# A change to a kernel

A Trainium2 kernel in Tile for eight cores. Each change is traced through the code before it is run; then its result is given, and at the end why.

## The reference

~~~python
import numpy as np
import jax
import jax.numpy as jnp
def _softmax(x, axis=-1):
    return jax.nn.softmax(x, axis=axis)
def _gelu(x):
    return jax.nn.gelu(x, approximate=True)
def _silu(x):
    return jax.nn.silu(x)
def _sigmoid(x):
    return jax.nn.sigmoid(x)
def _layernorm(x, axis=-1, eps=1e-05):
    m = jnp.mean(x, axis=axis, keepdims=True)
    v = jnp.var(x, axis=axis, keepdims=True)
    return (x - m) / jnp.sqrt(v + eps)
def _scatter_add(tgt, idx, src, axis=0):
    return tgt.at[idx].add(src)
def _segment_sum(src, seg, n):
    return jax.ops.segment_sum(src, seg, n)
kernel_name = 'mk_macaron_d1_jaxref_r8_df00b2'
def setup_float32(seed: int=0):
    np.random.seed(seed)
    _w = jnp.asarray
    def _L0_attn_setup():
        import jax, jax.numpy as jnp
        import numpy as np
        D_MODEL = 128
        key = jax.random.key(0)
        k1, k2, k3, k4 = jax.random.split(key, 4)
        B, T, D, E = (8, 256, 128, 128)
        x = jax.random.normal(k1, (B, T, D), dtype=jnp.float32)
        Wq = jax.random.normal(k2, (D, E), dtype=jnp.float32) * (1.0 / np.sqrt(D))
        Wk = jax.random.normal(k3, (D, E), dtype=jnp.float32) * (1.0 / np.sqrt(D))
        Wv = jax.random.normal(k4, (D, E), dtype=jnp.float32) * (1.0 / np.sqrt(D))
        return {'x': x, 'Wq': Wq, 'Wk': Wk, 'Wv': Wv}
    _L0_attn_in = _L0_attn_setup()
    def _L0_ffn_setup():
        import jax, jax.numpy as jnp
        import numpy as np
        B, S, H, NH, E, F = (4, 128, 128, 16, 8, 512)
        D = H // NH
        EPS = 1e-05
        def _layernorm(x, g, b):
            mu = jnp.mean(x, axis=-1, keepdims=True)
            var = jnp.var(x, axis=-1, keepdims=True)
            return (x - mu) * jax.lax.rsqrt(var + EPS) * g + b
        key = jax.random.key(0)
        ks = jax.random.split(key, 16)
        s = 0.02
        return {'x': jax.random.normal(ks[0], (B, S, H), jnp.float32), 'ln1_g': jnp.ones((H,), jnp.float32), 'ln1_b': jnp.zeros((H,), jnp.float32), 'ln2_g': jnp.ones((H,), jnp.float32), 'ln2_b': jnp.zeros((H,), jnp.float32), 'wq': jax.random.normal(ks[1], (H, H), jnp.float32) * s, 'bq': jnp.zeros((H,), jnp.float32), 'wk': jax.random.normal(ks[2], (H, H), jnp.float32) * s, 'bk': jnp.zeros((H,), jnp.float32), 'wv': jax.random.normal(ks[3], (H, H), jnp.float32) * s, 'bv': jnp.zeros((H,), jnp.float32), 'wo': jax.random.normal(ks[4], (H, H), jnp.float32) * s, 'bo': jnp.zeros((H,), jnp.float32), 'gate_w': jax.random.normal(ks[5], (H, E), jnp.float32) * s, 'gate_b': jnp.zeros((E,), jnp.float32), 'w1': jax.random.normal(ks[6], (E, H, F), jnp.float32) * s, 'b1': jnp.zeros((E, F), jnp.float32), 'w2': jax.random.normal(ks[7], (E, F, H), jnp.float32) * s, 'b2': jnp.zeros((E, H), jnp.float32)}
    _L0_ffn_in = _L0_ffn_setup()
    _d = {'L0_attn_x': _L0_attn_in['x'], 'L0_attn_Wq': _L0_attn_in['Wq'], 'L0_attn_Wk': _L0_attn_in['Wk'], 'L0_attn_Wv': _L0_attn_in['Wv'], 'L0_ffn_ln1_g': _L0_ffn_in['ln1_g'], 'L0_ffn_ln1_b': _L0_ffn_in['ln1_b'], 'L0_ffn_ln2_g': _L0_ffn_in['ln2_g'], 'L0_ffn_ln2_b': _L0_ffn_in['ln2_b'], 'L0_ffn_wq': _L0_ffn_in['wq'], 'L0_ffn_bq': _L0_ffn_in['bq'], 'L0_ffn_wk': _L0_ffn_in['wk'], 'L0_ffn_bk': _L0_ffn_in['bk'], 'L0_ffn_wv': _L0_ffn_in['wv'], 'L0_ffn_bv': _L0_ffn_in['bv'], 'L0_ffn_wo': _L0_ffn_in['wo'], 'L0_ffn_bo': _L0_ffn_in['bo'], 'L0_ffn_gate_w': _L0_ffn_in['gate_w'], 'L0_ffn_gate_b': _L0_ffn_in['gate_b'], 'L0_ffn_w1': _L0_ffn_in['w1'], 'L0_ffn_b1': _L0_ffn_in['b1'], 'L0_ffn_w2': _L0_ffn_in['w2'], 'L0_ffn_b2': _L0_ffn_in['b2']}
    _x0 = _d['L0_attn_x']
    _d['L0_attn_x'] = jax.random.normal(jax.random.fold_in(jax.random.key(0), 1), (4, 512, 128), dtype=_x0.dtype)
    del _x0
    return _d
def reference_float32(L0_attn_x, L0_attn_Wq, L0_attn_Wk, L0_attn_Wv, L0_ffn_ln1_g, L0_ffn_ln1_b, L0_ffn_ln2_g, L0_ffn_ln2_b, L0_ffn_wq, L0_ffn_bq, L0_ffn_wk, L0_ffn_bk, L0_ffn_wv, L0_ffn_bv, L0_ffn_wo, L0_ffn_bo, L0_ffn_gate_w, L0_ffn_gate_b, L0_ffn_w1, L0_ffn_b1, L0_ffn_w2, L0_ffn_b2):
    def _L0_attn_ref(x, Wq, Wk, Wv):
        import jax, jax.numpy as jnp
        import numpy as np
        D_MODEL = 128
        T = x.shape[1]
        Q = x @ Wq
        K = x @ Wk
        V = x @ Wv
        scale = 1.0 / jnp.sqrt(jnp.asarray(D_MODEL, dtype=x.dtype))
        w = jnp.einsum('bte,bse->bts', Q, K) * scale
        causal = jnp.tril(jnp.ones((T, T), dtype=bool))
        w = jnp.where(causal, w, -jnp.inf)
        w = jax.nn.softmax(w, axis=-1)
        return w @ V
    def _L0_ffn_ref(x, ln1_g, ln1_b, ln2_g, ln2_b, wq, bq, wk, bk, wv, bv, wo, bo, gate_w, gate_b, w1, b1, w2, b2):
        import jax, jax.numpy as jnp
        import numpy as np
        B, S, H, NH, E, F = (4, 128, 128, 16, 8, 512)
        D = H // NH
        EPS = 1e-05
        def _layernorm(x, g, b):
            mu = jnp.mean(x, axis=-1, keepdims=True)
            var = jnp.var(x, axis=-1, keepdims=True)
            return (x - mu) * jax.lax.rsqrt(var + EPS) * g + b
        b, s, h = x.shape
        hn = _layernorm(x, ln1_g, ln1_b)
        q = (hn @ wq + bq).reshape(b, s, NH, D).transpose(0, 2, 1, 3)
        k = (hn @ wk + bk).reshape(b, s, NH, D).transpose(0, 2, 1, 3)
        v = (hn @ wv + bv).reshape(b, s, NH, D).transpose(0, 2, 1, 3)
        scores = jnp.einsum('bhqd,bhkd->bhqk', q, k) / jnp.sqrt(jnp.float32(D))
        attn = jax.nn.softmax(scores, axis=-1)
        o = jnp.einsum('bhqk,bhkd->bhqd', attn, v)
        o = o.transpose(0, 2, 1, 3).reshape(b, s, h)
        x = x + (o @ wo + bo)
        hn2 = _layernorm(x, ln2_g, ln2_b).reshape(-1, h)
        logits = hn2 @ gate_w + gate_b
        idx = jnp.argmax(logits, axis=-1)
        mid = jax.nn.relu(jnp.einsum('th,ehf->etf', hn2, w1) + b1[:, None, :])
        y = jnp.einsum('etf,efh->eth', mid, w2) + b2[:, None, :]
        moe = y[idx, jnp.arange(hn2.shape[0])]
        return x + moe.reshape(b, s, h)
    x = L0_attn_x
    x = x + 0.5 * _L0_ffn_ref(_layernorm(x, axis=-1), L0_ffn_ln1_g, L0_ffn_ln1_b, L0_ffn_ln2_g, L0_ffn_ln2_b, L0_ffn_wq, L0_ffn_bq, L0_ffn_wk, L0_ffn_bk, L0_ffn_wv, L0_ffn_bv, L0_ffn_wo, L0_ffn_bo, L0_ffn_gate_w, L0_ffn_gate_b, L0_ffn_w1, L0_ffn_b1, L0_ffn_w2, L0_ffn_b2)
    x = x + _L0_attn_ref(_layernorm(x, axis=-1), L0_attn_Wq, L0_attn_Wk, L0_attn_Wv)
    x = x + 0.5 * _L0_ffn_ref(_layernorm(x, axis=-1), L0_ffn_ln1_g, L0_ffn_ln1_b, L0_ffn_ln2_g, L0_ffn_ln2_b, L0_ffn_wq, L0_ffn_bq, L0_ffn_wk, L0_ffn_bk, L0_ffn_wv, L0_ffn_bv, L0_ffn_wo, L0_ffn_bo, L0_ffn_gate_w, L0_ffn_gate_b, L0_ffn_w1, L0_ffn_b1, L0_ffn_w2, L0_ffn_b2)
    return x
_drawn_inputs = setup_float32
def setup_float32(seed=0):
    import zlib
    import numpy as np
    out = dict(_drawn_inputs(seed))
    spreads = {'L0_ffn_ln1_g': (1.0, 0.6),
     'L0_ffn_ln1_b': (0.0, 0.8),
     'L0_ffn_ln2_g': (1.0, 0.2),
     'L0_ffn_ln2_b': (0.0, 0.403),
     'L0_ffn_bq': (0.0, 0.8),
     'L0_ffn_bk': (0.0, 0.8),
     'L0_ffn_bv': (0.0, 0.442),
     'L0_ffn_bo': (0.0, 0.1),
     'L0_ffn_gate_b': (0.0, 0.1),
     'L0_ffn_b1': (0.0, 0.45),
     'L0_ffn_b2': (0.0, 0.1)}
    factors = {'L0_ffn_wq': 8.0, 'L0_ffn_wk': 8.0, 'L0_ffn_wv': 7.476, 'L0_ffn_wo': 3.194}
    for name, (base, spread) in spreads.items():
        noise = np.random.default_rng([zlib.crc32(name.encode()), seed]).standard_normal(out[name].shape)
        drawn = base * np.exp(spread * noise) if base else spread * noise
        out[name] = jnp.asarray(drawn.astype(out[name].dtype))
    for name, factor in factors.items():
        out[name] = (out[name] * factor).astype(out[name].dtype)
    return out
def setup_inputs():
    return {k: jnp.asarray(v).astype(jnp.bfloat16) for k, v in setup_float32(0).items()}
def reference(**inputs):
    out = reference_float32(**{k: v.astype(jnp.float32) for k, v in inputs.items()})
    return jax.tree.map(lambda v: v.astype(jnp.bfloat16), out)
~~~

## The kernel

This version passes the check below.

~~~python
import math
import concourse.bass as bass
from concourse import mybir
from concourse.libnrt import (
    TRN2_NUM_CORES_PER_NODE as NODE,
    PhysicalAddress,
    get_dma_mask_from_physical,
    logical_to_physical_core_id,
)
from concourse.kernels.custom_comms.operand import DstId, remote_transfer
F32 = mybir.dt.float32
F16 = mybir.dt.float16
BF = mybir.dt.bfloat16
I32 = mybir.dt.int32
U32 = mybir.dt.uint32
A = mybir.ActivationFunctionType
O = mybir.AluOpType
X = mybir.AxisListType.X
EPS = 1e-5
SH = 0.25
NEG = -30000.0
C1 = 35.0
RMAX, RMIN = 1e30, 1e-30
TINY = 1e-37
ISQ8 = 1.0 / math.sqrt(8.0)
ISQ128 = 1.0 / math.sqrt(128.0)
NE = 8
def input_shard_spec():
    return {}
def _arms(tc, engines):
    for arm in tc.SwitchCoreId(engines, n=2 * NODE):
        yield arm, arm.logical % 8
def _send(cc, arm, rank, sem, src, dst, n_eng):
    base = arm.logical - arm.logical % 8
    pd = logical_to_physical_core_id(base + rank, arm.node_id_4, trn_type="TRN2")
    m = get_dma_mask_from_physical(arm.pa.phys, pd)
    es = [e for e in range(16) if m >> e & 1][:n_eng]
    assert len(es) == n_eng
    pa = PhysicalAddress.from_phys(pd)
    cc.remote_dma_fused(
        [
            remote_transfer(
                dst_ids=[DstId(rid=pa.rid, pnc=pa.pnc)],
                dma_engine_mask=sum(1 << e for e in es),
                remote_sem=sem.sem,
                src=src,
                dst=dst,
            )
        ]
    )
QC = [0, 2]
PH = [[0, 1], [2, 3]]
class Kern:
    def __init__(self, tc, ins, out, cp, wp, ps_s, ps_m, ps_v):
        self.tc, self.nc, self.ins, self.out = tc, tc.nc, ins, out
        self.cp, self.wp, self.ps_s, self.ps_m, self.ps_v = cp, wp, ps_s, ps_m, ps_v
    def mps(self, shape, dt=F32):
        return self.ps_m.tile(shape, dt, tag="m", name="m")
    def load(self):
        nc, tc, cp, ins = self.nc, self.tc, self.cp, self.ins
        p = lambda n: ins["L0_ffn_" + n]
        w = {n: cp.tile([128, 128], BF, name=n) for n in ("wk", "wq", "wv", "wo", "Wq", "Wk", "Wv")}
        self.w = w
        self.vb = cp.tile([128, 8], BF, name="vb")
        self.gw = cp.tile([128, 8], BF, name="gw")
        self.row = cp.tile([1, 128 + 8], BF, name="row")
        o = 0
        self.b1b = [cp.tile([128, 2048], BF, name=f"b1b{i}") for i in range(2)]
        self.b2n = cp.tile([8, 128], BF, name="b2n")
        self.bor, o = self.row[:, o : o + 128], o + 128
        self.gbr = self.row[:, o : o + 8]
        self.w1 = [cp.tile([128, 4, 512], BF, name=f"w1{i}") for i in range(2)]
        self.w2 = cp.tile([128, 8, 4, 128], BF, name="w2")
        one = lambda ap: ap.rearrange("(o n) -> o n", o=1)
        col = lambda eng, i, n: eng.dma_start(out=self.vb[:, i : i + 1], in_=p(n)[:].rearrange("(p o) -> p o", o=1))
        self.xb = [cp.tile([128, 128], BF, name=f"xb{i}") for i in range(4)]
        xd = ins["L0_attn_x"]
        S, C, G = nc.sync, nc.scalar, nc.gpsimd
        col(C, 0, "ln1_g")
        col(C, 1, "ln1_b")
        col(C, 4, "bq")
        nc.scalar.preload_act_table_set("natural_log_exp_and_others")
        for arm, r in _arms(tc, [mybir.EngineType.SP]):
            h = r & 1
            for i, b in enumerate((h, 1 - h, 2 + h, 3 - h)):
                S.dma_start(out=self.xb[i][:], in_=xd[r // 2, b * 128 : b * 128 + 128, :])
        for n in ("wq", "wk", "wv"):
            S.dma_start(out=w[n][:], in_=p(n)[:, :])
        col(S, 2, "ln2_g")
        col(S, 3, "ln2_b")
        for i in range(2):
            S.dma_start(out=self.w1[i][:], in_=p("w1")[4 * i : 4 * i + 4, :, :].rearrange("e h f -> h e f"))
            S.dma_start(out=self.b1b[i][:], in_=one(p("b1")[4 * i : 4 * i + 4, :].flatten()).to_broadcast([128, 2048]))
        S.dma_start(out=w["wo"][:], in_=p("wo")[:, :])
        col(S, 5, "bv")
        S.dma_start(out=self.bor, in_=one(p("bo")[:]))
        S.dma_start(out=self.gw[:], in_=p("gate_w")[:, :])
        S.dma_start(out=self.gbr, in_=one(p("gate_b")[:]))
        S.dma_start(out=self.w2[:], in_=p("w2")[:, :, :].rearrange("e (p c) h -> p e c h", c=4))
        S.dma_start(out=self.b2n[:], in_=p("b2")[:, :])
        for n in ("Wq", "Wk", "Wv"):
            S.dma_start(out=w[n][:], in_=ins["L0_attn_" + n][:, :])
    def consts(self):
        nc, tc, cp = self.nc, self.tc, self.cp
        G, V = nc.gpsimd, nc.vector
        self.warm = cp.tile([128, 512], F16, name="warm")
        V.memset(self.warm[:], 0.0)
        self.eps = cp.tile([128, 2], F32, name="epst")
        V.memset(self.eps[:, 0:1], EPS)
        V.memset(self.eps[:, 1:2], EPS * EPS)
        self.mc1 = cp.tile([128, 1], F32, name="mc1")
        V.memset(self.mc1[:], -C1)
        self.mh2 = cp.tile([128, 4], F32, name="mh2")
        V.memset(self.mh2[:], -0.5)
        self.one1 = cp.tile([1, 128], F16, name="one1")
        V.memset(self.one1[:], 1.0)
        self.onesh = cp.tile([1, 128], F16, name="onesh")
        V.memset(self.onesh[:], 1.0 / (128.0 * SH))
        self.R = cp.tile([128, 68], F32, name="R")
        V.memset(self.R[:], 1.0)
        self.vaug = [[cp.tile([128, 8, 2, 9], F16, name=f"vaug{f}{c}") for c in range(4)] for f in range(2)]
        self.vaug2 = [cp.tile([128, 129], F16, name=f"vaug2{c}") for c in range(4)]
        for c in range(4):
            V.memset(self.vaug[0][c][:], 1.0)
        self.ident = cp.tile([128, 128], F16, name="ident")
        G.memset(self.ident[:], 1.0)
        G.affine_select(out=self.ident[:], in_=self.ident[:], compare_op=O.is_equal, fill=0.0, base=0, pattern=[[-1, 128]], channel_multiplier=1)
        mk = cp.tile([128, 4, 4], F32, name="mk")
        G.memset(mk[:], ISQ8)
        G.affine_select(out=mk[:], in_=mk[:], compare_op=O.is_ge, fill=0.0, base=0, pattern=[[-8, 4], [-32, 4]], channel_multiplier=1)
        G.affine_select(out=mk[:], in_=mk[:], compare_op=O.is_ge, fill=0.0, base=7, pattern=[[8, 4], [32, 4]], channel_multiplier=-1)
        self.mj = cp.tile([128, 4], F32, name="mj")
        self.vec = cp.tile([128, 6], F32, name="vec")
        self.g1, self.b1, self.g2, self.b2, self.bq, self.bv = (self.vec[:, i : i + 1] for i in range(6))
        V.tensor_reduce(self.mj[:], mk[:], axis=X, op=O.add)
    def consts1(self):
        G = self.nc.gpsimd
        G.tensor_copy(self.vec[:, 0:2], self.vb[:, 0:2])
        G.tensor_copy(self.vec[:, 4:5], self.vb[:, 4:5])
    def consts2(self):
        nc, tc, cp = self.nc, self.tc, self.cp
        G, V = nc.gpsimd, nc.vector
        G.tensor_copy(self.vec[:, 2:4], self.vb[:, 2:4])
        self.identb = cp.tile([128, 128], BF, name="identb")
        G.tensor_copy(self.identb[:], self.ident[:])
        self.iot = cp.tile([128, 8], F32, name="iot")
        G.iota(self.iot[:], pattern=[[1, 8]], base=0, channel_multiplier=0, allow_small_or_imprecise_dtypes=True)
        self.mask0 = cp.tile([128, 2, 2, 128], F16, name="mask0")
        G.memset(self.mask0[:], 0.0)
        for i in range(2):
            G.affine_select(out=self.mask0[:, i, i, :], in_=self.mask0[:, i, i, :], compare_op=O.is_ge, fill=NEG, base=0, pattern=[[1, 128]], channel_multiplier=-1)
        for arm, r in _arms(tc, [mybir.EngineType.Pool]):
            h = r & 1
            G.memset(self.mask0[:, 0, 1, :], NEG if h else 0.0)
            G.memset(self.mask0[:, 1, 0, :], 0.0 if h else NEG)
        for c in range(4):
            G.memset(self.vaug2[c][:], 1.0)
            G.memset(self.vaug[1][c][:], 1.0)
    def warm_up(self, k):
        for i in range(k):
            n = 2 if i == k - 1 else 1
            self.nc.tensor.matmul(self.V[:, 0:n, :], lhsT=self.warm[:, 0:128], rhs=self.warm[:, 0 : n * 160], start=True, stop=True, skip_group_check=True)
    def prep_attn2(self):
        nc, cp = self.nc, self.cp
        t = self.mps([128, 2, 128], BF)
        nc.tensor.transpose(t[:, 0, :], self.w["Wq"][:], self.identb[:])
        nc.tensor.transpose(t[:, 1, :], self.w["Wk"][:], self.identb[:])
        wt = cp.tile([128, 2, 128], BF, name="wqkT")
        nc.vector.tensor_copy(wt[:], t[:])
        a = self.mps([128, 128])
        nc.tensor.matmul(a[:], lhsT=wt[:, 0, :], rhs=wt[:, 1, :], start=True, stop=True)
        self.A2 = cp.tile([128, 128], F16, name="A2")
        nc.vector.tensor_scalar(self.A2[:], a[:], ISQ128, None, op0=O.mult)
    def prep_out(self):
        nc, cp = self.nc, self.cp
        b = self.mps([1, 128])
        nc.tensor.matmul(b[:], lhsT=self.vb[:, 5:6], rhs=self.w["wo"][:], start=True, stop=False)
        nc.tensor.matmul(b[:], lhsT=self.one1[:, 0:1], rhs=self.bor, start=False, stop=True)
        self.bo2 = cp.tile([1, 128], F16, name="bo2")
        nc.vector.tensor_copy(self.bo2[:], b[:])
    def prep_moe(self):
        nc, cp = self.nc, self.cp
        d = cp.tile([128, 1], F32, name="dcol")
        nc.gpsimd.tensor_scalar(d[:], self.b2, 1.0 / SH, None, op0=O.mult)
        nc.gpsimd.tensor_tensor(d[:], d[:], self.g2, op=O.subtract)
        nc.gpsimd.tensor_scalar(d[:], d[:], 1.0 / 128.0, None, op0=O.mult)
        D = cp.tile([128, 128], F16, name="Dm")
        nc.gpsimd.tensor_scalar(D[:], self.ident[:], self.g2, d[:], op0=O.mult, op1=O.add)
        self.W1 = [cp.tile([128, 512], F16, name=f"W1s{e}") for e in range(8)]
        self.GW = cp.tile([128, 8], F16, name="GWs")
        for e in range(8):
            c = self.mps([128, 512])
            nc.tensor.matmul(c[:], lhsT=D[:], rhs=self.w1[e // 4][:, e % 4, :], start=True, stop=True)
            nc.vector.scalar_tensor_tensor(self.W1[e][:], self.b1b[e // 4][:, e % 4 * 512 : e % 4 * 512 + 512], 1.0 / (128.0 * SH), c[:], op0=O.mult, op1=O.add)
            yield
        g = self.mps([128, 8])
        nc.tensor.matmul(g[:], lhsT=D[:], rhs=self.gw[:], start=True, stop=False)
        nc.tensor.matmul(g[:], lhsT=self.onesh[:], rhs=self.gbr, start=False, stop=True)
        nc.vector.tensor_copy(self.GW[:], g[:])
        self.prep_attn2()
        self.prep_out()
        yield
    def stats(self, mv, src, n=128):
        nc = self.nc
        st = self.wp.tile([128, 6], F32, tag="st", name="st", bufs=6)
        nc.vector.bn_stats(st[0:n], src)
        nc.vector.bn_aggr(mv, st[0:n])
    def rstd(self, out, var, n=128, k=1, double=False, act=True):
        nc = self.nc
        l = self.wp.tile([128, 4], F32, tag="ln", name="ln", bufs=8)[0:n, 0:k]
        if act:
            bias = self.eps[0:n, 1:2] if double else self.eps[0:n, 0:1]
            nc.scalar.activation(l, var, A.Ln, scale=1.0 + EPS if double else 1.0, bias=bias)
            nc.scalar.activation(out, l, A.Exp, scale=-0.5)
        else:
            if double:
                nc.vector.tensor_scalar(l, var, 1.0 + EPS, EPS * EPS, op0=O.mult, op1=O.add)
            else:
                nc.vector.tensor_scalar(l, var, EPS, None, op0=O.add)
            nc.gpsimd.tensor_tensor(out, l, self.mh2[0:n, 0:k], op=O.pow)
    def new_ffn(self, f, xs, qc, tag=""):
        cp = self.cp
        s = type("S", (), {})()
        s.f, s.xs, s.qc = f, xs, qc
        s.kT = [cp.tile([128, 128], F16, name=f"kT{tag}{f}{c}") for c in range(4)]
        s.Q = [cp.tile([128, 4, 128], F16, name=f"Q{tag}{f}{t}") for t in range(len(qc))]
        s.h0 = [cp.tile([128, 128], F32, name=f"h0{tag}{f}{t}") for t in range(len(qc))]
        s.tag = tag
        s.started = [False] * 2
        s.st = {}
        return s
    def front_stats(self, s, cs, act):
        k = len(cs)
        mv = self.cp.tile([128, k, 2], F32, name=f"mvf{s.tag}{s.f}{cs[0]}")
        r = self.cp.tile([128, k], F32, name=f"rf{s.tag}{s.f}{cs[0]}")
        r0 = self.cp.tile([128, k], F32, name=f"r0f{s.tag}{s.f}{cs[0]}")
        for i, c in enumerate(cs):
            self.stats(mv[:, i, :], s.xs[c])
            s.st[c] = (mv[:, i, 0:1], r[:, i : i + 1], r0[:, i : i + 1])
        self.rstd(r[:], mv[:, :, 1], k=k, double=True, act=act)
        self.rstd(r0[:], mv[:, :, 1], k=k, act=act)
    def front(self, s, c, act):
        nc, wp = self.nc, self.wp
        x = s.xs[c]
        mu, r1, r0 = s.st[c]
        xn = wp.tile([128, 128], F16, tag="xnf", name="xnf", bufs=4)
        nc.vector.tensor_scalar(xn[:], x, mu, r1, op0=O.subtract, op1=O.mult)
        tp = self.mps([128, 128], F16)
        nc.tensor.transpose(tp[:], xn[:], self.ident[:])
        hnT = wp.tile([128, 128], F16, tag="hnT", name="hnT", bufs=3)
        if act:
            nc.scalar.activation(hnT[:], tp[:], A.Identity, scale=self.g1, bias=self.b1)
        else:
            nc.vector.tensor_scalar(hnT[:], tp[:], self.g1, self.b1, op0=O.mult, op1=O.add)
        qt = s.qc.index(c) if c in s.qc else None
        n = 128 if qt is not None else 0
        kq = self.mps([128, 2, 128])
        if n:
            nc.tensor.matmul(kq[:, 0, 0:n], lhsT=self.w["wq"][:], rhs=hnT[:, 0:n], start=True, stop=True)
        nc.tensor.matmul(kq[:, 1, :], lhsT=self.w["wk"][:], rhs=hnT[:], start=True, stop=True)
        if n:
            nc.vector.scalar_tensor_tensor(
                s.Q[qt][:], kq[:, 0, 0:n].unsqueeze(1).to_broadcast([128, 4, n]), self.bq,
                self.mj[:].unsqueeze(2).to_broadcast([128, 4, n]), op0=O.add, op1=O.mult,
            )
        if act:
            nc.scalar.copy(s.kT[c][:], kq[:, 1, :])
        else:
            nc.vector.tensor_copy(s.kT[c][:], kq[:, 1, :])
        v = self.mps([128, 128])
        nc.tensor.matmul(v[:], lhsT=hnT[:], rhs=self.w["wv"][:], start=True, stop=True)
        nc.vector.tensor_copy(self.vaug[s.f][c][:, :, :, 0:8], v[:].rearrange("p (a h d) -> p a h d", h=2, d=8))
        if n:
            nc.gpsimd.tensor_scalar(s.h0[qt][:], x[0:n], mu[0:n], r0[0:n], op0=O.subtract, op1=O.mult)
    def exp_step(self, s, qt, c, gp):
        nc, wp = self.nc, self.wp
        pv = self.pv[qt]
        if not s.started[qt]:
            s.started[qt] = True
            nc.vector.memset(self.V[:, qt, :], TINY)
        S = self.ps_s.tile([128, 2, 512], F32, tag="S", name="S")
        for gg in range(2):
            rows = slice(32 * (2 * gp + gg), 32 * (2 * gp + gg) + 32)
            nc.tensor.matmul(S[:, gg, :], lhsT=s.kT[c][rows, :], rhs=s.Q[qt][rows, :, :].rearrange("p j q -> p (j q)"), start=True, stop=True)
        P = wp.tile([128, 8, 128], BF, tag="P", name="P", bufs=6)
        nc.scalar.activation(P[:].rearrange("p h q -> p (h q)"), S[:].rearrange("p g q -> p (g q)"), A.Exp, bias=self.mc1[:])
        va = self.vaug[s.f][c][:].rearrange("p a h e -> p a (h e)")
        for i in range(8):
            pr, hp = 4 * gp + i // 2, i % 2
            nc.tensor.matmul(pv[:, pr, 9 * hp : 9 * hp + 9], lhsT=P[:, i, :], rhs=va[:, pr, 8 * hp : 8 * hp + 9], start=False, stop=False, skip_group_check=True)
    def steps(self, s, qt, cs):
        for c in cs:
            for gp in (0, 1):
                self.exp_step(s, qt, c, gp)
                yield
    def tail(self, s, qt, dst, act, n_act, wide=False, hook=None, hook2=None):
        nc, wp = self.nc, self.wp
        pv = self.pv[qt % 2]
        c0 = s.f * 32 + qt % 2 * 16
        rec = self.R[:, c0 : c0 + 16].rearrange("p (a h) -> p a h", h=2)
        nc.vector.reciprocal(rec, pv[:, :, 8:10])
        on = wp.tile([128, 8, 2, 8], F16, tag="on", name="on")
        nc.vector.tensor_tensor(on[:], pv.rearrange("p a (h e) -> p a h e", h=2)[:, :, :, 0:8], rec.unsqueeze(3).to_broadcast([128, 8, 2, 8]), op=O.mult)
        pr = self.mps([128, 128])
        nc.tensor.matmul(pr[:], lhsT=self.one1[:], rhs=self.bo2[:], start=True, stop=False)
        tp = self.mps([128, 128], F16)
        nc.tensor.transpose(tp[:], on[:].rearrange("p a h d -> p (a h d)"), self.ident[:])
        oT = wp.tile([128, 128], F16, tag="oT", name="oT")
        nc.vector.tensor_copy(oT[:], tp[:])
        nc.tensor.matmul(pr[:], lhsT=oT[:], rhs=self.w["wo"][:], start=False, stop=True)
        xff = wp.tile([128, 128], F32, tag="xff", name="xff")
        nc.vector.tensor_tensor(xff[:], pr[:], s.h0[qt][:], op=O.add)
        yield
        mv = wp.tile([128, 2], F32, tag="mv2", name="mv2")
        self.stats(mv[:], xff[:])
        r2 = wp.tile([128, 1], F32, tag="r2", name="r2")
        self.rstd(r2[:], mv[:, 1:2], act=act)
        xn2 = wp.tile([128, 128], F16, tag="xn2", name="xn2")
        nc.vector.tensor_scalar(xn2[:], xff[:], mv[:, 0:1], r2[:], op0=O.subtract, op1=O.mult)
        tp2 = self.mps([128, 128], F16)
        nc.tensor.transpose(tp2[:], xn2[:], self.ident[:])
        xsT = wp.tile([128, 128], F16, tag="xsT", name="xsT")
        nc.vector.tensor_scalar(xsT[:], tp2[:], SH, None, op0=O.add)
        yield
        eb = 2 if wide else 1
        mids = {}
        def mid(e0):
            m = self.ps_s.tile([128, 2, 4, 128], F32, tag="S", name="S") if wide else self.mps([128, 1, 4, 128])
            for i in range(eb):
                for c in range(4):
                    nc.tensor.matmul(m[:, i, c, :], lhsT=self.W1[e0 + i][:, c::4], rhs=xsT[:], start=True, stop=True)
            mids[e0] = m
        lg = self.mps([128, 8])
        nc.tensor.matmul(lg[:], lhsT=xsT[:], rhs=self.GW[:], start=True, stop=True)
        mid(0)
        if wide:
            mid(2)
        lgs = wp.tile([128, 8], F32, tag="lgs", name="lgs")
        nc.vector.tensor_copy(lgs[:], lg[:])
        mx = wp.tile([128, 8], F32, tag="mx", name="mx")
        nc.vector.max(mx[:], lgs[:])
        ix = wp.tile([128, 8], U32, tag="ix", name="ix")
        nc.vector.max_index(ix[:], mx[:], lgs[:])
        ixf = wp.tile([128, 1], F32, tag="ixf", name="ixf")
        nc.gpsimd.tensor_copy(ixf[:], ix[:, 0:1])
        mh = wp.tile([128, 8], F32, tag="mh", name="mh")
        nc.gpsimd.tensor_scalar(mh[:], self.iot[:], ixf[:], 0.5, op0=O.is_equal, op1=O.mult)
        base = wp.tile([128, 128], F32, tag="base", name="base")
        nc.vector.scalar_tensor_tensor(base[:], xff[:], 0.5, s.xs[s.qc[qt]], op0=O.mult, op1=O.add)
        mh16 = wp.tile([128, 8], F16, tag="mh16", name="mh16")
        nc.gpsimd.tensor_copy(mh16[:], mh[:])
        acc = base
        if hook:
            hook()
        yield
        for e0 in range(0, 8, eb):
            m = mids[e0]
            mr = wp.tile([128, eb, 4, 128], F16, tag="mr%d" % eb, name="mr", bufs=3)
            k = e0 // eb
            if (k + 1) * n_act // (8 // eb) > k * n_act // (8 // eb):
                nc.scalar.activation(mr[:], m[:], A.Relu)
            else:
                nc.vector.tensor_scalar(mr[:], m[:], 0.0, None, op0=O.max)
            if not wide and e0 < 7:
                mid(e0 + 1)
            elif wide and e0 + 4 < 8:
                mid(e0 + 4)
            y = self.mps([128, eb, 128])
            for i in range(eb):
                for c in range(4):
                    nc.tensor.matmul(y[:, i, :], lhsT=mr[:, i, c, :], rhs=self.w2[:, e0 + i, c, :], start=(c == 0), stop=(c == 3))
            for i in range(eb):
                e = e0 + i
                nxt = dst if e == 7 else wp.tile([128, 128], F32, tag="acc", name="acc", bufs=4)[:]
                nc.vector.scalar_tensor_tensor(nxt, y[:, i, :], mh[:, e : e + 1], acc[:], op0=O.mult, op1=O.add)
                acc = nxt
            if e0 == 0:
                mt = self.mps([8, 128], F16)
                nc.tensor.transpose(mt[:], mh16[:], self.ident[:])
                mhT = wp.tile([8, 128], F16, tag="mhT", name="mhT")
                nc.vector.tensor_copy(mhT[:], mt[:])
            if e0 == 4 and hook2:
                hook2()
            if e0 == 2:
                bs = self.mps([128, 128])
                nc.tensor.matmul(bs[:], lhsT=mhT[:], rhs=self.b2n[:], start=True, stop=True)
                a2 = wp.tile([128, 128], F32, tag="acc", name="acc", bufs=4)
                nc.vector.tensor_tensor(a2[:], bs[:], acc, op=O.add)
                acc = a2[:]
            yield
    def attn2_x(self, c, act):
        nc, wp = self.nc, self.wp
        x = self.x1[c][:]
        mv = wp.tile([128, 2], F32, tag="mvf", name="mvf", bufs=4)
        r = wp.tile([128, 1], F32, tag="r1f", name="r1f", bufs=4)
        self.stats(mv[:], x)
        self.rstd(r[:], mv[:, 1:2], act=act)
        xn = wp.tile([128, 128], F16, tag="xnf", name="xnf", bufs=4)
        nc.vector.tensor_scalar(xn[:], x, mv[:, 0:1], r[:], op0=O.subtract, op1=O.mult)
        tp = self.mps([128, 128], F16)
        nc.tensor.transpose(tp[:], xn[:], self.ident[:])
        nc.vector.tensor_copy(self.xT[c][:], tp[:])
    def attn2(self, ph, act):
        nc, wp = self.nc, self.wp
        x1 = self.x1
        cs = PH[ph]
        for c in cs:
            self.attn2_x(c, act)
            yield
        nq = 128 * len(cs)
        GT = wp.tile([128, 256], F16, tag="GT", name="GT")
        for i, c in enumerate(cs):
            g = self.mps([128, 128])
            nc.tensor.matmul(g[:], lhsT=self.A2[:], rhs=self.xT[c][:], start=True, stop=True)
            nc.vector.tensor_copy(GT[:, i * 128 : i * 128 + 128], g[:])
        ks = list(range(cs[-1] + 1))
        P = wp.tile([128, 4, 256], BF, tag="P2", name="P2")
        Ss = []
        for kp in (cs,) if ph == 0 else (PH[0], cs):
            S = self.mps([128, 2, 256])
            Ss.append((kp, S))
            diag = kp is cs
            if diag:
                nc.tensor.matmul(S[:].rearrange("p a b -> p (a b)"), lhsT=self.ident[:], rhs=self.mask0[:].rearrange("p a b q -> p (a b q)"), start=True, stop=False, skip_group_check=True)
            for i, k in enumerate(kp):
                nc.tensor.matmul(S[:, i, :], lhsT=self.xT[k][:], rhs=GT[:], start=not diag, stop=True, skip_group_check=True)
        for c in cs:
            v = self.mps([128, 128])
            nc.tensor.matmul(v[:], lhsT=self.xT[c][:], rhs=self.w["Wv"][:], start=True, stop=True)
            nc.vector.tensor_copy(self.vaug2[c][:, 0:128], v[:])
        for kp, S in Ss:
            nc.scalar.activation(P[:, kp[0] : kp[0] + 2, :], S[:], A.Exp)
        yield
        for i, c in enumerate(cs):
            o = self.mps([128, 129])
            for k in ks:
                nc.tensor.matmul(o[:], lhsT=P[:, k, i * 128 : i * 128 + 128], rhs=self.vaug2[k][:], start=(k == 0), stop=(k == ks[-1]))
            rec = self.R[:, 64 + c : 65 + c]
            nc.vector.reciprocal(rec, o[:, 128:129])
            nc.vector.scalar_tensor_tensor(self.x2[c][:], o[:, 0:128], rec, x1[c][:], op0=O.mult, op1=O.add)
            yield
    def forward(self):
        nc, tc, cp = self.nc, self.tc, self.cp
        self.x1 = [cp.tile([128, 128], F32, name=f"x1{c}") for c in range(4)]
        self.x2 = [cp.tile([128, 128], F32, name=f"x2{c}") for c in range(4)]
        self.xT = [cp.tile([128, 128], F16, name=f"xT{c}") for c in range(4)]
        res = [cp.tile([128, 128], BF, name=f"res{t}") for t in range(2)]
        allr = [cp.tile([128, 8, 128], BF, name=f"allr{t}") for t in range(2)]
        bad = cp.tile([1, 1], F32, name="bad")
        allf = cp.tile([1, 8], F32, name="allf")
        x1 = self.x1
        xdst = [x1[1][:], x1[3][:]]
        self.V = self.ps_v.tile([128, 2, 160], F32, name="V")
        self.pv = [self.V[:, i, :].rearrange("p (a e) -> p a e", e=20) for i in range(2)]
        self.warm_up(36)
        with tc.collective(replica_groups=[list(range(8))], shared_outs=xdst + [a[:] for a in allr] + [allf[:]], sems=5) as cc:
            def send1(qt):
                for arm, r in _arms(tc, [mybir.EngineType.Pool]):
                    _send(cc, arm, r ^ 1, cc.sems[qt], x1[QC[qt]][:], xdst[qt], 16)
            def send_flag():
                hi = cp.tile([128, 68], F32, name="f_hi")
                lo = cp.tile([128, 68], F32, name="f_lo")
                nc.gpsimd.tensor_scalar(hi[:], self.R[:], RMAX, None, op0=O.is_gt)
                nc.gpsimd.tensor_scalar(lo[:], self.R[:], RMIN, None, op0=O.is_lt)
                nc.gpsimd.tensor_tensor(hi[:], hi[:], lo[:], op=O.add)
                nc.vector.tensor_reduce(lo[:, 0:1], hi[:], axis=X, op=O.max)
                nc.gpsimd.tensor_reduce(bad[:], lo[:, 0:1], axis=mybir.AxisListType.XYZWC, op=O.max)
                for arm, r in _arms(tc, [mybir.EngineType.Pool]):
                    _send(cc, arm, 0, cc.sems[4], bad[:], allf[:, r : r + 1], 1)
            flag = cp.tile([1, 1], I32, name="flag")
            self.flag = flag
            def take_flags():
                for arm, r in _arms(tc, [mybir.EngineType.Pool]):
                    if r == 0:
                        cc.wait_inc(cc.sems[4], 8, acquire=[allf[:]])
                        nc.gpsimd.tensor_reduce(flag[:], allf[:], axis=mybir.AxisListType.XYZWC, op=O.max)
                    else:
                        nc.gpsimd.memset(flag[:], 0)
            def send2(qt):
                for arm, r in _arms(tc, [mybir.EngineType.Pool]):
                    _send(cc, arm, 0, cc.sems[2 + qt], res[qt][:], allr[qt][:, r, :], NE)
            xs1 = [t[:] for t in self.xb]
            s1 = self.new_ffn(0, xs1, QC)
            s2 = self.new_ffn(1, [t[:] for t in self.x2], QC)
            def chain1(qt, act, n_act, fact, wide=False):
                while "prep" not in done:
                    yield
                yield from self.tail(s1, qt, x1[QC[qt]][:], act, n_act, wide)
                send1(qt)
                yield
                while qt and f"a{qt - 1}" not in done:
                    yield
                cc.wait_inc(cc.sems[qt], 16, acquire=[xdst[qt]])
                yield from self.attn2(qt, act)
                done.add(f"a{qt}")
                self.front_stats(s2, PH[qt], fact)
                for c in PH[qt]:
                    self.front(s2, c, fact)
                    yield
            def chain2(qt, act, n_act, wide):
                yield from self.tail(s2, qt, res[qt][:], act, n_act, wide, *((send_flag, take_flags) if qt else ()))
                send2(qt)
                yield
            def chain_prep():
                self.front_stats(s1, [1, 2, 3], True)
                for c in (1, 2, 3):
                    self.front(s1, c, False)
                    yield
                self.consts2()
                g = self.prep_moe()
                while next(g, "end") != "end":
                    next(g, "end")
                    yield
            done, live = set(), []
            def start(name, gen):
                live.append((name, gen))
                next(gen)
            def tick():
                for it in list(live):
                    if next(it[1], "end") == "end":
                        live.remove(it)
                        done.add(it[0])
            def exps(s, items):
                for qt, cs, need, after in items:
                    while not all(n in done for n in need):
                        tick()
                    for _ in self.steps(s, qt, cs):
                        tick()
                    for name, g in after:
                        start(name, g())
            self.front_stats(s1, [0], True)
            self.front(s1, 0, True)
            start("prep", chain_prep())
            C = [lambda q=q, a=a: chain1(q, *a) for q, a in enumerate(((False, 0, False), (False, 2, True, True)))]
            D = [lambda q=q, a=a: chain2(q, *a) for q, a in enumerate(((False, 0, False), (True, 2, True)))]
            exps(s1, [(0, [0], [], []), (0, [1, 2, 3], [], [("c0", C[0])]), (1, range(4), [], [("c1", C[1])])])
            exps(s2, [(0, [0, 1], ["c0"], []), (0, [2, 3], ["c1"], [("d0", D[0])]), (1, range(4), [], [("d1", D[1])])])
            while live:
                tick()
            for arm, r in _arms(tc, [mybir.EngineType.Pool, mybir.EngineType.SP]):
                if r == 0:
                    for qt in range(2):
                        n, lo = 128, 256 * qt
                        cc.wait_inc(cc.sems[2 + qt], 8 * NE, acquire=[allr[qt][:]])
                        for h in range(2):
                            nc.sync.dma_start(
                                out=self.out[:, lo + h * n : lo + h * n + n, :].rearrange("b p f -> p b f"),
                                in_=allr[qt][:, h::2, :],
                            )
    def safe_softmax(self, S, nk, m0, P):
        nc, wp = self.nc, self.wp
        m = wp.tile([128, 2], F32, tag="sm", name="sm")
        nc.vector.tensor_reduce(m[:, 0:m0], S, axis=X, op=O.max)
        n = wp.tile([128, 2], F32, tag="sn", name="sn")
        nc.vector.tensor_scalar(n[:, 0:m0], m[:, 0:m0], -1.0, None, op0=O.mult)
        for i in range(m0):
            nc.scalar.activation(P[:, i, :], S[:, i, :], A.Exp, bias=n[:, i : i + 1])
    def safe_T(self, P, nk):
        nc, wp = self.nc, self.wp
        t = self.mps([128, 4, 128], F16)
        for c in range(nk):
            nc.tensor.transpose(t[:, c, :], P[:, c * 128 : c * 128 + 128], self.ident[:])
        T = wp.tile([128, 4, 128], F16, tag="sT", name="sT")
        nc.vector.tensor_copy(T[:, 0:nk, :], t[:, 0:nk, :])
        return T
    def safe_ffn(self, s, dst, after):
        nc, wp = self.nc, self.wp
        self.front_stats(s, [0, 1, 2, 3], True)
        for c in range(4):
            self.front(s, c, False)
        for qt in range(4):
            pv = self.pv[qt % 2]
            nc.vector.memset(self.V[:, qt % 2, :], 0.0)
            for pr in range(8):
                S = self.ps_s.tile([128, 2, 512], F32, tag="S", name="S")
                for hp in range(2):
                    g, j = pr // 2, pr % 2 * 2 + hp
                    rows = slice(32 * g, 32 * g + 32)
                    for c in range(4):
                        nc.tensor.matmul(S[:, hp, c * 128 : c * 128 + 128], lhsT=s.Q[qt][rows, j, :], rhs=s.kT[c][rows, :], start=True, stop=True)
                P = wp.tile([128, 2, 512], F16, tag="sP", name="sP")
                self.safe_softmax(S[:], 512, 2, P)
                for hp in range(2):
                    T = self.safe_T(P[:, hp, :], 4)
                    for c in range(4):
                        va = self.vaug[s.f][c][:].rearrange("p a h e -> p a (h e)")
                        nc.tensor.matmul(pv[:, pr, 9 * hp : 9 * hp + 9], lhsT=T[:, c, :], rhs=va[:, pr, 8 * hp : 8 * hp + 9], start=False, stop=False, skip_group_check=True)
            for _ in self.tail(s, qt, dst(qt), True, 0):
                pass
            after(qt)
    def safe(self):
        nc, tc, cp, wp = self.nc, self.tc, self.cp, self.wp
        rows = [0, 1, 2, 3]
        xd = self.ins["L0_attn_x"]
        v = nc.values_load(self.flag[0:1, 0:1], min_val=0, max_val=2)
        with tc.If(v != 0):
            mask = cp.tile([128, 128], F32, name="smask")
            nc.gpsimd.memset(mask[:], 0.0)
            nc.gpsimd.affine_select(out=mask[:], in_=mask[:], compare_op=O.is_ge, fill=NEG, base=0, pattern=[[-1, 128]], channel_multiplier=1)
            xs = [cp.tile([128, 128], BF, name=f"sx{c}") for c in rows]
            s1 = self.new_ffn(0, [t[:] for t in xs], rows, "s")
            s2 = self.new_ffn(1, [t[:] for t in self.x2], rows, "s")
            with tc.For_i(0, 4, 1) as b:
                for c in rows:
                    nc.sync.dma_start(out=xs[c][:], in_=xd[bass.ds(b, 1), c * 128 : c * 128 + 128, :].rearrange("b p f -> p (b f)"))
                self.safe_ffn(s1, lambda qt: self.x1[qt][:], lambda qt: None)
                for c in rows:
                    self.attn2_x(c, True)
                    t = self.mps([128, 128])
                    nc.tensor.matmul(t[:], lhsT=self.xT[c][:], rhs=self.w["Wv"][:], start=True, stop=True)
                    nc.vector.tensor_copy(self.vaug2[c][:, 0:128], t[:])
                    g = self.mps([128, 128])
                    nc.tensor.matmul(g[:], lhsT=self.A2[:], rhs=self.xT[c][:], start=True, stop=True)
                    GT = wp.tile([128, 128], F16, tag="sG", name="sG")
                    nc.vector.tensor_copy(GT[:], g[:])
                    S = self.ps_s.tile([128, 2, 512], F32, tag="S", name="S")
                    for k in range(c + 1):
                        nc.tensor.matmul(S[:, 0, k * 128 : k * 128 + 128], lhsT=GT[:], rhs=self.xT[k][:], start=True, stop=True)
                    diag = S[:, 0, c * 128 : c * 128 + 128]
                    nc.vector.tensor_tensor(diag, diag, mask[:], op=O.add)
                    nk = 128 * (c + 1)
                    P = wp.tile([128, 2, 512], F16, tag="sP", name="sP")
                    self.safe_softmax(S[:, 0:1, 0:nk], nk, 1, P[:, 0:1, 0:nk])
                    T = self.safe_T(P[:, 0, :], c + 1)
                    o = self.mps([128, 129])
                    for k in range(c + 1):
                        nc.tensor.matmul(o[:], lhsT=T[:, k, :], rhs=self.vaug2[k][:], start=(k == 0), stop=(k == c))
                    rec = wp.tile([128, 1], F32, tag="srec", name="srec")
                    nc.vector.reciprocal(rec[:], o[:, 128:129])
                    nc.vector.scalar_tensor_tensor(self.x2[c][:], o[:, 0:128], rec[:], self.x1[c][:], op0=O.mult, op1=O.add)
                ro = [wp.tile([128, 128], BF, tag="sro", name="sro", bufs=4) for _ in rows]
                self.safe_ffn(
                    s2,
                    lambda qt: ro[qt][:],
                    lambda qt: nc.sync.dma_start(out=self.out[bass.ds(b, 1), qt * 128 : qt * 128 + 128, :].rearrange("b p f -> p (b f)"), in_=ro[qt][:]),
                )
def kernel(tc, ins, outs):
    nc = tc.nc
    PS = bass.MemoryType.PSUM
    with (
        tc.tile_pool(name="cp", bufs=1) as cp,
        tc.tile_pool(name="wp", bufs=2) as wp,
        tc.tile_pool(name="ps_s", bufs=2, space=PS) as ps_s,
        tc.tile_pool(name="ps_m", bufs=3, space=PS) as ps_m,
        tc.tile_pool(name="ps_v", bufs=1, space=PS) as ps_v,
    ):
        k = Kern(tc, ins, outs[0], cp, wp, ps_s, ps_m, ps_v)
        k.consts()
        k.load()
        k.consts1()
        k.forward()
        k.safe()
~~~

## The check

Each version is built for the chip and then run in the instruction-level simulator with its race detector on. The run must end, and the outputs must be finite and agree with the reference within bounds. A version can fail by a data race, a semaphore race, a deadlock, NaN or inf, wrong values, a read of memory that it has not written, or a refusal by the build. The simulator fills memory that was never written with NaN and refuses most reads of bytes that still belong to an earlier tile. Tile gives a tile its slot at its first write; tiles of one tag take their slots in the order in which the code first writes them, while other ready work may be reordered; a deadlock over slots is found when the kernel is built.

## Change 1, to the kernel above

~~~diff
--- before.py
+++ after.py
@@ -125,7 +125,7 @@
         self.ident = cp.tile([128, 128], F16, name="ident")
         G.memset(self.ident[:], 1.0)
         G.affine_select(out=self.ident[:], in_=self.ident[:], compare_op=O.is_equal, fill=0.0, base=0, pattern=[[-1, 128]], channel_multiplier=1)
-        mk = cp.tile([128, 4, 4], F32, name="mk")
+        mk = self.mk = cp.tile([128, 4, 4], F32, name="mk")
         G.memset(mk[:], ISQ8)
         G.affine_select(out=mk[:], in_=mk[:], compare_op=O.is_ge, fill=0.0, base=0, pattern=[[-8, 4], [-32, 4]], channel_multiplier=1)
         G.affine_select(out=mk[:], in_=mk[:], compare_op=O.is_ge, fill=0.0, base=7, pattern=[[8, 4], [32, 4]], channel_multiplier=-1)
@@ -223,7 +223,7 @@
         s = type("S", (), {})()
         s.f, s.xs, s.qc = f, xs, qc
         s.kT = [cp.tile([128, 128], F16, name=f"kT{tag}{f}{c}") for c in range(4)]
-        s.Q = [cp.tile([128, 4, 128], F16, name=f"Q{tag}{f}{t}") for t in range(len(qc))]
+        s.Q = [cp.tile([128, 4 if tag else 16, 128], F16, name=f"Q{tag}{f}{t}") for t in range(len(qc))]
         s.h0 = [cp.tile([128, 128], F32, name=f"h0{tag}{f}{t}") for t in range(len(qc))]
         s.tag = tag
         s.started = [False] * 2
@@ -258,18 +258,24 @@
         if n:
             nc.tensor.matmul(kq[:, 0, 0:n], lhsT=self.w["wq"][:], rhs=hnT[:, 0:n], start=True, stop=True)
         nc.tensor.matmul(kq[:, 1, :], lhsT=self.w["wk"][:], rhs=hnT[:], start=True, stop=True)
-        if n:
-            nc.vector.scalar_tensor_tensor(
-                s.Q[qt][:], kq[:, 0, 0:n].unsqueeze(1).to_broadcast([128, 4, n]), self.bq,
-                self.mj[:].unsqueeze(2).to_broadcast([128, 4, n]), op0=O.add, op1=O.mult,
-            )
+        def heads(gs):
+            for g in gs:
+                mk = self.mj[:] if s.tag else self.mk[:, :, g]
+                nc.vector.scalar_tensor_tensor(
+                    s.Q[qt][:, 4 * g : 4 * g + 4, :], kq[:, 0, 0:n].unsqueeze(1).to_broadcast([128, 4, n]), self.bq,
+                    mk.unsqueeze(2).to_broadcast([128, 4, n]), op0=O.add, op1=O.mult,
+                )
         if act:
             nc.scalar.copy(s.kT[c][:], kq[:, 1, :])
         else:
             nc.vector.tensor_copy(s.kT[c][:], kq[:, 1, :])
+        if n:
+            heads(range(1 if s.tag else 2))
         v = self.mps([128, 128])
         nc.tensor.matmul(v[:], lhsT=hnT[:], rhs=self.w["wv"][:], start=True, stop=True)
         nc.vector.tensor_copy(self.vaug[s.f][c][:, :, :, 0:8], v[:].rearrange("p (a h d) -> p a h d", h=2, d=8))
+        if n and not s.tag:
+            heads((2, 3))
         if n:
             nc.gpsimd.tensor_scalar(s.h0[qt][:], x[0:n], mu[0:n], r0[0:n], op0=O.subtract, op1=O.mult)
     def exp_step(self, s, qt, c, gp):
@@ -280,8 +286,8 @@
             nc.vector.memset(self.V[:, qt, :], TINY)
         S = self.ps_s.tile([128, 2, 512], F32, tag="S", name="S")
         for gg in range(2):
-            rows = slice(32 * (2 * gp + gg), 32 * (2 * gp + gg) + 32)
-            nc.tensor.matmul(S[:, gg, :], lhsT=s.kT[c][rows, :], rhs=s.Q[qt][rows, :, :].rearrange("p j q -> p (j q)"), start=True, stop=True)
+            h = 4 * (2 * gp + gg)
+            nc.tensor.matmul(S[:, gg, :], lhsT=s.kT[c][:], rhs=s.Q[qt][:, h : h + 4, :].rearrange("p j q -> p (j q)"), start=True, stop=True)
         P = wp.tile([128, 8, 128], BF, tag="P", name="P", bufs=6)
         nc.scalar.activation(P[:].rearrange("p h q -> p (h q)"), S[:].rearrange("p g q -> p (g q)"), A.Exp, bias=self.mc1[:])
         va = self.vaug[s.f][c][:].rearrange("p a h e -> p a (h e)")
~~~

### Trace

1. The hunks, in order.
   - `consts`: `mk = self.mk = cp.tile([128, 4, 4], F32, name="mk")` keeps the mask tile reachable. Same pool, name and shape.
   - `new_ffn`: `s.Q` becomes `[128, 16, 128]` F16 when `tag` is empty and stays `[128, 4, 128]` for tag `"s"`.
   - `front`: the one vector write of `s.Q[qt]` becomes `heads(gs)`, one write per group `g`, reading `self.mk[:, :, g]` or `self.mj`. It moves behind the `kT` copy. Groups 2 and 3 come after the `vaug` copy, so `kq` (tag `m`, 3 slots) is still read after `v` has been written.
   - `exp_step`: the score matmul contracts all 128 rows of `kT[c]` with `Q[:, h:h+4, :]`, `h = 4 * (2 * gp + gg)`, into the same `S[:, gg, :]`.

2. Mask contents. The first select keeps `mk[p, a, b]` where `p - 8a - 32b >= 0`. The second has base 7 and keeps it where `7 + 8a + 32b - p >= 0`. So `mk[p, j, g]` is ISQ8 for p in [32g+8j, 32g+8j+7] and zero elsewhere. Examples: (j=0, g=0) gives rows 0-7; (j=1, g=2) gives 72-79; (j=3, g=3) gives 120-127. `mj` sums the innermost axis, which is g, so `mj[p, j]` marks `(p mod 32) // 8 == j`. Is `[:, :, g]` the right index? Yes: the last axis has pattern step 32, so it selects the 32-row group.

3. Shapes of the new vector operands. `self.mk[:, :, g]` is [128, 4] with an element step of 4. `unsqueeze(2)` and the broadcast make [128, 4, 128] with steps 4 and 0. The output `Q[:, 4g:4g+4, :]` is [128, 4, 128], and `kq[:, 0, 0:n]` broadcasts to the same shape. `n` is 128 whenever `heads` is called. One tensor input is in PSUM and one in SBUF, and the scalar `self.bq` is an SBUF column. The Trainium skill's PSUM page allows a VectorE instruction one PSUM tensor input, so this is within the rule; all operands start at partition 0, so no quadrant mismatch arises. The name `mk` inside `heads` is local and hides nothing read later.

4. Who writes `self.mk` before the first read? Three GpSimd instructions in `consts`, which runs before `forward`. Tile orders the vector reads behind them through the tile's accesses. Does the longer life let another tile take its bytes? It is a uniquely named tile in a pool with `bufs=1`; no other `cp.tile` is named `mk`, and its later readers extend the life of that same tile. `self.bq` is `vec[:, 4:5]`, filled by `consts1` before `forward`. Closed.

5. Coverage of Q. On the main path (tag empty), `heads(range(2))` writes slots 0-7 and `heads((2, 3))` writes 8-15, so all 16 are written. On the safe path `range(1)` gives g=0, slots 0-3 of a 4-slot tile, with `mj` as before; `if n and not s.tag` skips the second call. No index leaves the tile.

6. Head order in `exp_step`. For gp=0: gg=0 reads slots 0-3, gg=1 reads 4-7. For gp=1: 8-11 and 12-15. `S[:, gg, j*128 + q]` therefore holds head `8gp + 4gg + j`, and `P[:, i, :]` holds head `8gp + i`. The value matmul uses `pr = 4*gp + i//2`, `hp = i%2`, so head `2*pr + hp = 8gp + i`. For gp=1, i=5: pr=6, hp=1, head 13, and slot 13 is g=3, j=1, rows 104-111. That agrees with the query columns of head 13.

7. Does the 128-row contraction change the score? Before, 32 rows were summed with `mj` selecting 8. Now 128 rows are summed with `mk` selecting the same 8. The other rows of Q are `(q + bq) * 0`, and `kT[c]` is wholly written by the copy of `kq[:, 1, :]`, so zero meets finite numbers. The scores are the same products plus zeros. The scale is still ISQ8 once.

8. Matmul legality. `lhsT` is [128, 128], `rhs` flattens to a contiguous [128, 512] F16, and the output is 512 fp32, exactly one 2 KiB bank. The skill's TensorE page gives 128×512 as the moving maximum. The two `gg` matmuls write different banks with `start=True`, so neither clears the other's bits. The former row tiles are gone, and with them any concern over concurrent row groups.

9. Slots of tag `m`. In `front`, `kq` now lives beside `v`: two live tiles, against one before. What else can be held across yields while a front runs? Non-wide `tail` holds one `mid`; `attn2` reads its score tiles before yielding.
   - The `prep` fronts precede any tail body, since `chain1` spins until `"prep"` is in `done`.
   - Fronts of `c0` overlap `c1`, whose tail is `wide` and keeps its mids in `ps_s`.
   - Fronts of `c1` come after `a0`, when the tail of `c0` is finished. `d0`, non-wide, starts after an item that needs `c1`.

   So a front meets at most `kq` and `v`. Even with one held `mid` the count would be three, the size of the pool.

10. Could the later reads of `kq` close a cycle? `heads((2, 3))` needs only `kq`, `bq` and `mk`. `v` needs one free slot; when it is first written `tp` has its reader `hnT` earlier in the code, and only `kq` stays held. Code order is thus a schedule that always advances. In the safe loop nothing holds `kq` past `v`.

11. Bank access to `kq`. For c=0 with `act` true, `nc.scalar.copy` reads `kq[:, 1, :]` and VectorE reads `kq[:, 0, :]` in the same bank (256 fp32, 1 KiB). The PSUM page warns that even two engines' reads collide there. Tile serializes two engines on one bank within a tensor, so the order is now ScalarE, then VectorE, with a wait. `v` occupies another slot, hence another bank, so PE writing it meets no reader of `kq`.

12. Write before read of Q in code order. `s1.Q[0]` comes from `front(s1, 0, True)` before `exps`. `s1.Q[1]` belongs to chunk 2: `prep` fronts chunk 1 on start and chunk 2 on the first tick, long before qt=1. `s2.Q[0]` comes under `c0`, which is needed by its item; `s2.Q[1]` under `c1`, needed by the item before the qt=1 steps. Both halves are written in the same `front` call, so no yield separates them, and Tile makes the score matmuls wait for them.

13. Space. Four Q tiles grow from 1 to 4 KiB per partition, +12 KiB. Large items are about 92 KiB for `cp` and 43 KiB for `wp`, near 135 KiB against about 208 usable. It fits. The PSUM pools are unchanged: 4 + 3 + 1 banks.

14. Forecast. No semaphore, remote transfer or destination is touched. The riskiest new access is the read of `kq` by `heads((2, 3))` after `v` has been allocated. It closes on `ps_m` having `bufs=3`, with at most two of its slots held by a front. Head indexing closes on the mask's last axis being the 32-row group. A pass is expected.

Verdict before the run: it passes the check (chance of passing: 93 in 100).

### Result

The version passed the check.

## Why change 1 passed

A near version gave wrong values:

~~~text
AssertionError: relative error 6.938144e-01 > 2e-2
assert 0.6938144482936587 < 0.02
~~~

From that version to this one:

~~~diff
--- before.py
+++ after.py
@@ -259,7 +259,7 @@
             nc.tensor.matmul(kq[:, 0, 0:n], lhsT=self.w["wq"][:], rhs=hnT[:, 0:n], start=True, stop=True)
         nc.tensor.matmul(kq[:, 1, :], lhsT=self.w["wk"][:], rhs=hnT[:], start=True, stop=True)
-        if n:
-            for g in range(1 if s.tag else 4):
-                mk = self.mj[:] if s.tag else self.mk[:, g, :]
+        def heads(gs):
+            for g in gs:
+                mk = self.mj[:] if s.tag else self.mk[:, :, g]
                 nc.vector.scalar_tensor_tensor(
                     s.Q[qt][:, 4 * g : 4 * g + 4, :], kq[:, 0, 0:n].unsqueeze(1).to_broadcast([128, 4, n]), self.bq,
@@ -270,7 +270,11 @@
         else:
             nc.vector.tensor_copy(s.kT[c][:], kq[:, 1, :])
+        if n:
+            heads(range(1 if s.tag else 2))
         v = self.mps([128, 128])
         nc.tensor.matmul(v[:], lhsT=hnT[:], rhs=self.w["wv"][:], start=True, stop=True)
         nc.vector.tensor_copy(self.vaug[s.f][c][:, :, :, 0:8], v[:].rearrange("p (a h d) -> p a h d", h=2, d=8))
+        if n and not s.tag:
+            heads((2, 3))
         if n:
             nc.gpsimd.tensor_scalar(s.h0[qt][:], x[0:n], mu[0:n], r0[0:n], op0=O.subtract, op1=O.mult)
~~~

The rule comes from the code: score slot `4 * g + j` must hold the query rows of head `4 * g + j`, because `exp_step` reads `s.Q[qt][:, h : h + 4, :]` with `h = 4 * (2 * gp + gg)` and `P[:, i, :]` meets the value columns of `pr, hp = 4 * gp + i // 2, i % 2`.

The mask decides which rows each slot keeps. `pattern=[[-8, 4], [-32, 4]]` gives the middle axis of `mk` the step 8 and the last axis the step 32. `self.mk[:, :, g]` therefore fixes the 32-row group and runs j over its four heads, rows 32g+8j to 32g+8j+7.

The near version read `self.mk[:, g, :]`, which has the same shape but fixes the step-8 axis. Slot 4g+j then kept rows 32j+8g to 32j+8g+7, head 4j+g. Only slots 0, 5, 10 and 15, where g equals j, were right; the other twelve paired one head's scores with another head's values. The numbers stay finite, which matches `relative error 6.938144e-01 > 2e-2`.

The same diff also moves groups 0 and 1 behind the `kT` copy and groups 2 and 3 behind the `vaug` copy. That changes only when they are written, not their contents. Changing the index alone was not run.

The trace in hindsight. The forecast was right. Steps 2 and 6 decided it: step 2 asked whether `[:, :, g]` is the right index and closed it on the step-32 axis, and step 6 matched slot 13 to head 13, rows 104-111. With `[:, g, :]` slot 13 would hold head 7, rows 56-63.



The passing run settles that the later read of `kq` in `heads((2, 3))` causes no deadlock over tag `m`, and that the larger Q tiles fit. The space sum in step 13 was only approximate. A chip run of this version was not run.

To carry over. When a mask is sliced per group instead of reduced over an axis, work out from the `affine_select` pattern steps which axis is the group, and follow one off-diagonal head to its value columns: with two axes of size 4 the wrong slice has a legal shape.
